# A change to a kernel

A Trainium2 kernel in Tile. Each change is traced through the code before it is run; then its result is given, and at the end why.

## The inputs

From the reference program:

~~~python
kernel_name = 'mk_cond_resid_d1_seqx_r2_c37050'
_drawn_inputs = setup_inputs
def setup_inputs(seed: int=0):
    np.random.seed(seed)
    _w = jnp.asarray
    def _rec_inputs():
        import jax
        import jax.numpy as jnp
        _rk = jax.random.key(seed)
        x = 7.22e-05 + 1 * jax.random.normal(jax.random.fold_in(_rk, 1), (8, 512, 1024), jnp.float32)
        _lenS = 512 - jax.random.randint(jax.random.fold_in(_rk, 7), (8,), 0, max(1, 512 // 4) + 1, jnp.int32)
        _lenS2 = 512 - jax.random.randint(jax.random.fold_in(_rk, 8), (8,), 0, max(1, 512 // 4) + 1, jnp.int32)
        cond_2048 = jax.random.bernoulli(jax.random.fold_in(_rk, 11), 0.5063, (8, 1024)).astype(jnp.float32)
        return (x, cond_2048)
    x, cond_2048 = _rec_inputs()
    def _L0_cond_setup():
        import jax, jax.numpy as jnp
        import numpy as np
        NH = 8
        NEG = -1e+30
        key = jax.random.key(seed)
        k1, k2, k3, k4 = jax.random.split(key, 4)
        B, D, T = (4, 512, 1024)
        x = jax.random.normal(k1, (B, D, T), dtype=jnp.float32)
        mask = jax.random.randint(k2, (B, T), 0, 2).astype(jnp.float32)
        lim = float(np.sqrt(6.0 / (D + D)))
        Wq = jax.random.uniform(k3, (D, D), dtype=jnp.float32, minval=-lim, maxval=lim)
        Wo = jax.random.uniform(k4, (D, D), dtype=jnp.float32, minval=-lim, maxval=lim)
        return {'x': x, 'mask': mask, 'Wq': Wq, 'Wo': Wo}
    _L0_cond_all = _L0_cond_setup()
    _L0_cond_in = {k: v for k, v in _L0_cond_all.items() if k in ('Wq', 'Wo')}
    del _L0_cond_all
    return {'x': x, 'cond_2048': cond_2048, 'L0_cond_Wq': _L0_cond_in['Wq'], 'L0_cond_Wo': _L0_cond_in['Wo']}
def setup_inputs(seed=0):
    import zlib
    import numpy as np
    out = dict(_drawn_inputs(seed))
    spreads = {}
    factors = {}
    for name, (base, spread) in spreads.items():
        noise = np.random.default_rng([zlib.crc32(name.encode()), seed]).standard_normal(out[name].shape)
        drawn = base * np.exp(spread * noise) if base else spread * noise
        out[name] = jnp.asarray(drawn.astype(out[name].dtype))
    for name, factor in factors.items():
        out[name] = (out[name] * factor).astype(out[name].dtype)
    return out
~~~

## The kernel

This version passes the check below. Parts that the changes do not touch are left out, as marked.

~~~python
import math
from collections import defaultdict, deque
from contextlib import ExitStack
import concourse.bass as bass
import concourse.tile as tile
from concourse import mybir
from concourse.masks import make_identity
from concourse._compat import with_exitstack
F32 = mybir.dt.float32
I32 = mybir.dt.int32
AF = mybir.ActivationFunctionType
ALU = mybir.AluOpType
# ... lines 13 to 18 left out
Q = 32
# ... lines 20 to 23 left out
def attention_of_all_tokens(ctx, tc, x, mask, out, ident, wqT, woT):
    nc = tc.nc
    B, D, T = x.shape
    P = 128
    DK = D // NH
    SCALE = 1.0 / math.sqrt(DK)
    ND = D // P
    NT = T // P
    NB = 512
    NN = T // NB
    G = NB // P
    A = P // Q
    sb = ctx.enter_context(tc.tile_pool(name="gsb", bufs=2))
    ps = ctx.enter_context(tc.tile_pool(name="gps", bufs=2, space=PSUM))
    dr = ctx.enter_context(tc.tile_pool(name="gdr", bufs=2, space=DRAM))
    def bank(name):
        return ps.tile([P, NB], F32, tag="t", name=name, bufs=4)
    xs, cqs, ncs, npens = {}, {}, {}, {}
    def load_batch(b):
        xs[b] = []
        for c in range(ND):
            xt = sb.tile([P, T], F32, tag="x", name=f"x_{b}_{c}", bufs=ND)
            nc.sync.dma_start(xt, x[b, c * P : (c + 1) * P, :])
            xs[b].append(xt)
    def load_mask(b):
# ... lines 49 to 58 left out
        npen = sb.tile([P, T], F32, tag="npen", name=f"npen_{b}")
# ... lines 60 to 63 left out
    def prep_tasks(b, pr):
        nm = f"{b}_{pr}"
        qT = sb.tile([P, T], F32, tag="qT", name=f"qT_{nm}", bufs=1)
        def project(n):
            cols = slice(n * NB, (n + 1) * NB)
            pq = bank(f"pq_{nm}_{n}")
            for dc in range(ND):
                nc.tensor.matmul(
                    pq,
                    wqT[:, dc, pr * P : (pr + 1) * P],
                    xs[b][dc][:, cols],
                    start=(dc == 0),
                    stop=(dc == ND - 1),
                )
            nc.scalar.copy(qT[:, cols], pq)
            if n < NN - 1:
                return
            for h in range(2):
                rows = slice(h * DK, (h + 1) * DK)
                q2 = sb.tile([P, T], F32, tag="q2", name=f"q2_{nm}_{h}", bufs=3)
                nc.sync.dma_start(q2[0:DK, :], qT[rows, :])
                nc.sync.dma_start(q2[DK:P, 0:NB], qT[rows, NB:T])
                nc.sync.dma_start(q2[DK:P, NB:T], qT[rows, 0:NB])
                k2 = sb.tile([P, NB], F32, tag="k2", name=f"k2_{nm}_{h}", bufs=3)
                nc.gpsimd.tensor_tensor(k2, q2[:, 0:NB], ncs[b], ALU.mult)
                q2s[b, pr, h], k2s[b, pr, h] = q2, k2
        def values():
            v = sb.tile([P, T], F32, tag="v", name=f"v_{nm}", bufs=1)
# ... lines 92 to 94 left out
            vds[b, pr] = dr.tile([P, T], F32, tag="vd", name=f"vd_{nm}", bufs=3)
            nc.sync.dma_start(vds[b, pr], v)
        return [lambda n=n: project(n) for n in range(NN)] + [values]
    vds = {}
    def spread(b, pr, h):
        if (b, pr) not in vds:
            return
        v4 = sb.tile([P, DK, T // Q], F32, tag="v4", name=f"v4_{b}_{pr}_{h}", bufs=2)
# ... lines 103 to 109 left out
    def scores(u):
        b, pr, h, c = u
        nm = "%d_%d_%d_%d" % u
        q2, k2 = q2s[b, pr, h], k2s[b, pr, h]
        s = ps.tile([P, T], F32, tag="s", name=f"s_{nm}")
        for r in range(2):
            at = (c * P + r * NB) % T
# ... lines 117 to 123 left out
        if c == 0:
            sums[b, pr, h] = sb.tile([P, NT], F32, tag="sum", name=f"sum_{nm}")
            rs[b, pr, h] = sb.tile([P, T // Q, NT, Q], F32, tag="r", name=f"r_{nm}")
        e = sb.tile([P, T], F32, tag="e", name=f"e_{nm}", bufs=3)
# ... lines 128 to 136 left out
        b, pr, h, c = u
# ... lines 138 to 143 left out
    def shares(head):
        b, pr, h = head
        nm = "%d_%d_%d" % head
        ri = ris.pop(head)
        pt = bank(f"pr_{nm}")
        nc.tensor.transpose(pt[:NT, :P], ri, ident)
        rt = sb.tile([NT, P], F32, tag="rt", name=f"rt_{nm}")
        nc.scalar.copy(rt, pt[:NT, :P])
        row = dr.tile([NT, P], F32, tag="row", name=f"row_{nm}")
        nc.sync.dma_start(row, rt)
        if h == 0:
            rbs[b, pr] = sb.tile([P, T], F32, tag="rb", name=f"rb_{nm}", bufs=1)
# ... lines 156 to 159 left out
    def attend(head, part):
        b, pr, h = head
        nm = "%d_%d_%d" % head
        v4, r = v4s[head], rs[head]
        if part == 0:
            avs[head] = [bank(f"av_{nm}_{a}") for a in range(A)]
        av = avs[head]
        for g in range(part * A // 2, (part + 1) * A // 2):
            for t in range(NT):
                m = t % 2
                for a in range(A):
                    nc.tensor.matmul(
                        av[a][m * DK : (m + 1) * DK, 0 : NT * Q],
# ... lines 173 to 180 left out
        if h == 0:
            tes[b, pr] = [
                sb.tile([P, NT, A, Q], F32, tag=f"te{m}", name=f"te{m}_{nm}", bufs=1)
                for m in range(2)
            ]
            cTs[b, pr] = [
                sb.tile([P, NB], F32, tag="cT", name=f"cT_{nm}_{n}", bufs=10) for n in range(NN)
            ]
        te = tes[b, pr]
        for a in range(A):
            for m in range(2):
                nc.scalar.copy(
                    te[m][rows, :, a, :],
                    av[a][m * DK : (m + 1) * DK, 0 : NT * Q].rearrange("p (c j) -> p c j", j=Q),
# ... lines 195 to 207 left out
    def output(b, ec, n):
        nm = f"{b}_{ec}_{n}"
# ... lines 210 to 212 left out
        po = bank(f"po_{nm}")
# ... lines 214 to 222 left out
        nc.scalar.copy(o, po)
# ... lines 224 to 228 left out
    with tc.manual_schedule():
# ... lines 230 to 236 left out
        for i in range(len(heads) + 1):
            head = heads[i] if i < len(heads) else None
            before = heads[i - 1] if i else None
            if head:
                b, pr, h = head
                if h == 0:
                    nxt = order.index((b, pr)) + 1
                    if nxt < len(order):
                        preps.extend(prep_tasks(*order[nxt]))
# ... lines 246 to 270 left out
def attention_of_kept_tokens(ctx, tc, x, mask, wq, wo, out, ident, wqT, woT, verdict, flag):
    nc = tc.nc
    B, D, T = x.shape
    P = 128
    DK = D // NH
    SCALE = 1.0 / math.sqrt(DK)
    ND = D // P
    NT = T // P
    NB = 512
    NN = T // NB
    G = NB // P
    A = P // Q
    NQ = 4
    NC = -(-LONG // P)
    LAST = NC - 1
    LP = LAST * P
# ... lines 287 to 291 left out
    def fit_to(n):
        nonlocal NK, KH, END
        NK, KH, END = n, n // 2, n - LP
        assert max(Q, END) in (Q, DK)
        sizes[:] = [P] * LAST + [END]
        places[:] = [slice(END + c * P, END + (c + 1) * P) for c in range(LAST)] + [slice(0, END)]
    sb = ctx.enter_context(tc.tile_pool(name="fsb", bufs=2))
    ps = ctx.enter_context(tc.tile_pool(name="fps", bufs=2, space=PSUM))
    dr = ctx.enter_context(tc.tile_pool(name="fdr", bufs=2, space=DRAM))
    keep = ctx.enter_context(tc.tile_pool(name="keep", bufs=1))
    quadrant = keep.tile([P, A], F32, name="quadrant")
    within = keep.tile([P, Q], F32, name="within")
    key = keep.tile([P, NC], F32, name="key")
    kept = keep.tile([P, B], F32, name="kept")
    origin = keep.tile([P, B, NT], I32, name="origin")
    placed = keep.tile([P, B, NT], F32, name="placed")
    block_origin = keep.tile([P, NT], I32, name="block_origin")
    pads = keep.tile([P, B, NC], F32, name="pads")
    pens = keep.tile([P, B, NC], F32, name="pens")
    blanks = keep.tile([P, B, NC], F32, name="blanks")
    low = keep.tile([P, 2, LAST], F32, name="low")
    lowest = keep.tile([P, DK], F32, name="lowest")
    sums = [keep.tile([P, 2, NC], F32, name=f"sums_{i}") for i in range(2)]
    ris = [keep.tile([P, Q], F32, name=f"ris_{i}") for i in range(2)]
    homes = [keep.tile([B * NT, P], F32, name=f"home_{i}") for i in range(2)]
    seen = {}
    ranks = dr.tile([B * NT, P], F32, name="ranks", bufs=1)
    rows_of_x = [dr.tile([T + 1, D], F32, name=f"xd_{b}", bufs=1) for b in range(B)]
    def bank(name, tag="t"):
        return ps.tile([P, NB], F32, tag=tag, name=name, bufs=2)
    weights = {}
    xs, xbars, xmeans, xins, xcs, searches = {}, {}, {}, {}, {}, {}
    stores = [[], []]
    def load_piece(b, r, d, queue=None):
        if r == 0 and d == 0:
            xs[b] = []
        if d == 0:
            xs[b].append(sb.tile([P, ND, NB], F32, tag="x", name=f"x_{b}_{r}", bufs=NN))
        rows = x[b, d * P : (d + 1) * P, r * NB : (r + 1) * NB]
        (queue or nc.sync).dma_start(xs[b][r][:, d, :], rows)
# ... lines 332 to 338 stand in the diff
        nc.vector.transpose(
            xt.rearrange("p k (d f) -> p k d f", d=ND),
            xs[0][r][:, :, at : at + n].rearrange("p d (k t) -> p k d t", t=Q),
        )
        for a in range(A):
            rows = rows_of_x[0][:T, a * P : (a + 1) * P]
            to = rows.rearrange("(a k t) c -> a t k c", a=A, t=Q)[i]
            (nc.sync, nc.gpsimd)[a % 2].dma_start(to, xt[a * Q : (a + 1) * Q, :, :])
    def turn(b, i):
        n = T // NQ
        r, at = divmod(i * n, NB)
        xt = sb.tile([P, n // Q, P], F32, tag="xt", name=f"xt_{b}_{i}", bufs=2)
        nc.vector.transpose(
            xt.rearrange("p k (d f) -> p k d f", d=ND),
            xs[b][r][:, :, at : at + n].rearrange("p d (k t) -> p k d t", t=Q),
        )
        def store():
            for a in range(A):
                rows = rows_of_x[b][:T, a * P : (a + 1) * P]
# ... lines 358 to 361 left out
                nc.sync.dma_start(to, xt[a * Q : (a + 1) * Q, :, :])
        stores[1].append(store)
    def end_rows(b, queue=None):
        (queue or nc.gpsimd).dma_start(rows_of_x[b][T : T + 1, :], seen["zero"])
    def add_features(b, i):
        r, d = divmod(i, ND)
        if i == 0:
            xbars[b] = (sb if b else keep).tile([P, ND, NN], F32, tag=f"xbar_{min(b, 1)}", name=f"xbar_{b}")
        junk = sb.tile([P, NB], F32, tag="junka", name=f"junka_{b}_{i}", bufs=1)
        nc.scalar.activation(junk, xs[b][r][:, d, :], AF.Copy, accum_out=xbars[b][:, d, r : r + 1])
# ... lines 372 to 381 left out
    def place_ranks(b):
        rank = sb.tile([P, T], F32, tag="rank", name=f"rank_{b}", bufs=1)
# ... lines 384 to 386 left out
        else:
            source = keep.tile([P, NC], I32, name="source_0")
        searches[b] = rank, found, source
    def load_ranks(b, queue=None):
# ... lines 391 to 395 left out
    def search(b, i):
        rank, found, source = searches[b]
        junk = sb.tile([P, T], F32, tag="junk", name=f"junk_{b}_{i}", bufs=1)
        col = slice(i, i + 1)
        n = T - i * P
# ... lines 401 to 404 left out
    def gather(b, i):
# ... lines 406 to 408 left out
        xin = sb.tile([P, D], F32, tag="xin", name=f"xin_{b}_{i}", bufs=NC)
# ... lines 410 to 416 left out
    def collect(b, i, tag="t", copy=None):
        n = sizes[i]
        xin = xins[b][i]
        pt = bank(f"xc_{b}_{i}", tag)
        for d in range(ND):
            nc.tensor.transpose(
                pt[:, d * n : (d + 1) * n], xin[:n, d * P : (d + 1) * P], ident[:n, :n]
            )
        (copy or nc.vector.tensor_copy)(
            xcs[b][:, :, i * P : i * P + n],
            pt[:, : ND * n].rearrange("p (d n) -> p d n", d=ND),
        )
    def put_mean(b):
        xcs[b] = sb.tile([P, ND, NK + 1], F32, tag="xc", name=f"xc_{b}", bufs=2)
        pm = bank(f"mean_{b}")
        for d in range(ND):
            nc.tensor.matmul(
                pm[d * Q : (d + 1) * Q, :A], within, xmeans[b][:, d, :], start=True, stop=True
            )
# ... lines 436 to 447 stand in the diff
        for hf in range(2):
            n = KH + hf
            for d in range(ND):
                nc.tensor.matmul(
                    pqs[pair][hf][:, :n],
                    wqT[:, d, pr * P : (pr + 1) * P],
                    xcs[b][:, d, hf * KH : hf * KH + n],
                    start=(d == 0),
# ... lines 456 to 465 stand in the diff
                hf = r ^ cross
                n = KH + hf
                for h in range(2):
                    at = pr * P + h * DK
                    mm = nc.tensor.matmul(
                        pqs[pair][hf][heads[h], :n],
                        wqT[rows, d, at : at + DK],
                        xcs[b][rows, d, hf * KH : hf * KH + n],
                        start=(not cross and d == 0),
                        stop=(cross == 1 and d == ND - 1),
                    )
                    if cross:
                        pass_gate(mm)
        if cross:
            take_queries(pair)
    def take_queries(pair):
        b, pr = pair
        qT = qTs[pair]
        lo, hi = pqs.pop(pair)
        note(nc.scalar.copy(qT[:, :KH], lo[:, :KH]))
# ... lines 486 to 491 left out
        qms[pair] = sb.tile([P, 1], F32, tag="qm", name=f"qm_{b}_{pr}", bufs=4)
        nc.vector.tensor_copy(qms[pair], hi[:, KH : KH + 1])
    def turn_values(pair):
# ... lines 495 to 497 left out
        pts = [bank(f"v_{nm}_{h}") for h in range(2)]
# ... lines 499 to 516 left out
    def square(pair):
        sq = sb.tile([P, NC, P], F32, tag="sq", name="sq_%d_%d" % pair, bufs=1)
        nc.scalar.activation(sq, vs[pair], AF.Square)
        return sq
    def top_of(pair, sq):
        nm = "%d_%d" % pair
        lengths = sb.tile([P, 2 * NC], F32, tag="len", name=f"len_{nm}")
        nc.vector.tensor_reduce(
            lengths,
            sq.rearrange("p c (h d) -> p (c h) d", h=2),
            axis=AX.X,
            op=ALU.add,
        )
        tops[pair] = sb.tile([P, 1], F32, tag="top", name=f"top_{nm}")
        nc.vector.tensor_reduce(tops[pair], lengths, axis=AX.X, op=ALU.max)
    def bias_of(pair):
        b, pr = pair
        nm = f"{b}_{pr}"
        top = tops.pop(pair)
        pts = [bank(f"top_{nm}_{r}") for r in range(2)]
# ... lines 537 to 553 left out
    def blank_share(pair):
        b, pr = pair
        nm = f"{b}_{pr}"
# ... lines 557 to 566 left out
    def open_slot():
        gate[0] = reader[0] or reader[1]
        reader[0] = None
# ... lines 570 to 573 left out
    def scores(pair, c):
        qT, nm = qTs[pair], "%d_%d_%d" % (*pair, c)
        acc = sums[pair[1] % 2]
        if c < LAST:
            e = sb.tile([P, 2, 2, KH], F32, tag="e", name=f"e_{nm}", bufs=4)
            s = [ps.tile([P, 2, NB], F32, tag="s", name=f"s_{nm}_{h}") for h in range(2)]
            for hf in range(2):
                for h in range(2):
                    for r in range(2):
                        to = slice(r * DK, (r + 1) * DK)
                        at = c * P + r * DK
                        nc.tensor.matmul(
                            s[h][to, hf, :KH],
                            qT[heads[h], at : at + DK],
                            qT[heads[h], hf * KH : (hf + 1) * KH],
# ... lines 589 to 592 left out
        else:
            e = sb.tile([P, 2, KH], F32, tag="el", name=f"el_{nm}")
            s = ps.tile([P, 2, NB], F32, tag="s", name=f"s_{nm}")
            for h in range(2):
                for hf in range(2):
                    to = slice(hf * DK, (hf + 1) * DK)
                    nc.tensor.matmul(
                        s[to, h, :KH],
                        qT[heads[h], LP : LP + DK],
                        qT[heads[h], hf * KH : (hf + 1) * KH],
# ... lines 603 to 618 left out
    def weigh(pair, c, cross):
# ... lines 620 to 622 left out
        if c == 0 and first:
            avs[pair] = [bank("av_%d_%d_%d" % (*pair, hf), "av") for hf in range(2)]
        for r in range(2):
            rows = slice(r * DK, (r + 1) * DK)
            hf = r ^ cross
            for h in range(2):
                mm = nc.tensor.matmul(
                    avs[pair][hf][heads[h], :KH],
                    v[rows, c, heads[h]],
                    e[rows, h, hf, :] if c < LAST else e[rows, h, :],
                    start=(c == 0 and first),
                    stop=(c == LAST),
                )
                pass_gate(mm)
    def weigh_behind(pair, before, c):
        cross = c in (2, 4)
        if c == 0:
            if before:
                weigh(before, LAST - 1, cross)
                weigh(before, LAST, cross)
            return
        if c > 1:
            weigh(pair, c - 2, cross)
        weigh(pair, c - 1, cross)
# ... lines 647 to 649 left out
    def end_values(pair):
        cT = place_contexts(pair)
        for hf, av in enumerate(avs.pop(pair)):
            read = nc.scalar.copy(cT[:, hf * KH : (hf + 1) * KH], av[:, :KH])
        note(read)
    def end_values_last(pair):
        cT = place_contexts(pair)
        for hf, av in enumerate(avs.pop(pair)):
            if hf:
                sum_last(pair)
            cols = slice(hf * KH, (hf + 1) * KH)
            nc.vector.tensor_tensor(cT[:, cols], av[:, :KH], rbs[pair][:, cols], ALU.mult)
# ... lines 662 to 666 left out
    def spread(pair, inv):
        rb = rbs[pair] = sb.tile([P, W], F32, tag="rb", name="rb_%d_%d" % pair)
        for at, n in ((0, LAST), (LAST, 1)):
            pt = bank("rb_%d_%d" % (pair[1], at))
            for i in range(n):
                for h in range(2):
                    nc.tensor.matmul(
                        pt[h * DK : (h + 1) * DK, i * P : (i + 1) * P],
# ... lines 675 to 679 left out
            note(nc.scalar.copy(rb[:, at * P : (at + n) * P], pt[:, : n * P]))
    def inverses(pair):
        b, pr = pair
# ... lines 683 to 686 left out
        nc.vector.tensor_tensor(low, low, acc[:, :, :LAST], ALU.min)
        nc.vector.tensor_scalar(acc[:, :, :LAST], acc[:, :, :LAST], TINY, None, ALU.max)
        inv = ri[:, : 2 * NC].rearrange("p (h c) -> p h c", h=2)
        nc.vector.reciprocal(inv[:, :, :LAST], acc[:, :, :LAST])
        nc.vector.tensor_copy(inv[:, :, LAST], acc[:, :, LAST])
        return inv
    def invert(pair):
        b, pr = pair
        inverses(pair)
        ri = ris[pr % 2]
        rt = sb.tile([P, Q], F32, tag="rt", name=f"rt_{b}_{pr}")
        nc.vector.transpose(rt, ri)
        row = dr.tile([2, NC, A, Q], F32, tag="row", name=f"row_{b}_{pr}")
# ... lines 700 to 704 left out
    def load_inverses(pair):
        b, pr = pair
        row = inverted.pop(pair)
        rb = sb.tile([P, W], F32, tag="rb", name=f"rb_{b}_{pr}")
# ... lines 709 to 726 left out
    ods, gs, wholes, pos, inverted = {}, {}, {}, {}, {}
    def place_outputs(b):
        if b not in ods:
            ods[b] = dr.tile([NK, D], F32, tag="od", name=f"od_{b}")
        return ods[b]
    def output(b, i, k=0, of=1):
        n = max(Q, sizes[i])
        parts = P // n
        w = D // parts
        if k == 0:
            pos[b, i] = sb.tile([P, D], F32, tag="oc", name=f"oc_{b}_{i}", bufs=NC)
        oc = pos[b, i]
        cols = slice(k * w // of, (k + 1) * w // of)
        po = bank(f"po_{b}_{i}_{k}")
        for pr in range(ND):
# ... lines 742 to 749 left out
        note(nc.scalar.copy(oc[:, cols], po[:, cols]))
# ... lines 751 to 758 left out
    def last_products(b, i, prs, po):
        n = max(Q, sizes[i])
        for pr in prs:
            first, last = pr == prs[0], pr == prs[-1]
            if i < LAST:
# ... lines 764 to 768 left out
            w = D * n // P
# ... lines 770 to 777 left out
    def width(i):
        return D * max(Q, sizes[i]) // P
    def begin_output(b, i):
        po = bank(f"pa_{b}_{i}")
        last_products(b, i, range(ND - 1), po)
        pa = sb.tile([P, D], F32, tag="xin", name=f"pa_{b}_{i}", bufs=NC)
        note(nc.scalar.copy(pa[:, : width(i)], po[:, : width(i)]))
        partials[i] = pa
    def end_output(b, i, tag):
        n, w = max(Q, sizes[i]), width(i)
        od = place_outputs(b)
        po = bank(f"po_{b}_{i}", tag)
        last_products(b, i, [ND - 1], po)
        oc = sb.tile([P, D], F32, tag="oc", name=f"oc_{b}_{i}", bufs=NC)
        nc.vector.tensor_tensor(oc[:, :w], po[:, :w], partials[i][:, :w], ALU.add)
        if i < LAST:
# ... lines 794 to 797 left out
                od[places[i], j * w : (j + 1) * w], oc[j * n : j * n + sizes[i], :w]
            )
    def place_blocks():
        for a in range(A):
            for j in range(A):
                nc.gpsimd.tensor_copy(
                    block_origin[a * Q : (a + 1) * Q, j::A],
                    placed[j * Q : (j + 1) * Q, 0, a * (NT // A) : (a + 1) * (NT // A)],
                )
    def in_blocks(t):
        return t.rearrange("(k f) (a n) -> a f k n", f=Q, a=A)
    def load_rows(b, i):
        g = sb.tile([P, D], F32, tag="g", name=f"g_{b}_{i}", bufs=NT)
        if b:
            nc.sync.dma_start(g, rows_of_x[b][i * P : (i + 1) * P, :])
        else:
            rows = rows_of_x[b][:T, :].rearrange("(a n) c -> a n c", a=A)
            for a in range(A):
                nc.sync.dma_start(g[a * Q : (a + 1) * Q, :], rows[a, i * Q : (i + 1) * Q, :])
# ... lines 817 to 823 stand in the diff
            gs.pop((b, i)).rearrange("p (a d f) -> p a d f", a=A, d=ND),
        )
        n = NT if b + 3 < B else G
        if (i + 1) % n == 0:
            cols = slice((i + 1 - n) * Q, (i + 1) * Q)
            def store(a):
                nc.sync.dma_start(
                    in_blocks(out[b])[a][:, :, cols], whole[a * Q : (a + 1) * Q, :, cols]
                )
            stores[0].extend(lambda a=a: store(a) for a in range(A))
    def fetch_last(b):
        for i in range(NT):
            tag, bufs = ("xin", NC) if i < NC else ("g", NT)
            g = sb.tile([P, D], F32, tag=tag, name=f"g_{b}_{i}", bufs=bufs)
            rows = min(NK, END + (i + 1) * P)
            nc.gpsimd.indirect_dma_start(
                out=g,
                out_offset=None,
                in_=ods[b][0:rows, :],
                in_offset=bass.IndirectOffsetOnAxis(ap=origin[:, b, i : i + 1], axis=0),
# ... lines 844 to 855 left out
    def finish_tokens(b, i):
        r, at = divmod(i * P, NB)
        xr = xs[b][r][:, :, at : at + P]
        pt = bank(f"o_{b}_{i}", ("t", "av")[i % 2])
        for d in range(ND):
            cols = slice(d * P, (d + 1) * P)
            nc.tensor.transpose(pt[:, cols], gs[b, i][:, cols], ident)
        nc.vector.tensor_tensor(xr, pt.rearrange("p (d t) -> p d t", d=ND), xr, ALU.add)
        nc.scalar.dma_start(
            out[b, :, i * P : (i + 1) * P].rearrange("(d p) t -> p d t", d=ND), xr
        )
    def issue_stores(n=1):
        for store in stores[1]:
            store()
        stores[1] = stores[0][:n]
        stores[0] = stores[0][n:]
    pairs = [(b, pr) for b in range(B) for pr in range(ND)]
    def load_weights(w, nm, queue=None):
        ws = []
        for e in range(ND):
            t = sb.tile([P, D], F32, tag="g", name=f"{nm}_{e}", bufs=NT)
# ... lines 877 to 882 stand in the diff
            for k in range(ND):
                at = k * P + d * Q
                nc.tensor.matmul(
                    pt[k * Q : (k + 1) * Q, e * P : (e + 1) * P],
                    weights["wq"][e][:, at : at + Q],
                    ident,
                    start=True,
# ... lines 890 to 897 stand in the diff
            )
        nc.scalar.copy(
            woT[:, d, :].rearrange("p (a d f) -> p a d f", a=A, d=ND),
            pt.rearrange("p (d a f) -> p a d f", a=A, d=ND),
        )
    def early():
        BC = B * NT
        mrow = keep.tile([BC, P], F32, name="mrow")
        nc.sync.dma_start(mrow, mask.rearrange("b (c p) -> (b c) p", p=P))
        for r in range(NN):
            for d in range(ND):
                load_piece(0, r, d)
        weights["wq"] = load_weights(wq, "wq")
        seen["zero"] = keep.tile([1, D], F32, name="zero")
        nc.gpsimd.memset(seen["zero"], 0.0)
        end_rows(0, nc.scalar)
        make_identity(nc, ident)
        ones = keep.tile([P, P], F32, name="ones")
        nc.gpsimd.memset(ones, 1.0)
        upto = keep.tile([P, P], F32, name="upto")
        before = keep.tile([BC, B, NT], F32, name="before")
        same = keep.tile([BC, B], F32, name="same")
# ... lines 920 to 939 left out
        totals = keep.tile([BC, 2], F32, name="totals")
        spread = keep.tile([BC, 2, P], F32, name="spread")
        odd = keep.tile([BC, P], F32, name="odd")
# ... lines 943 to 947 left out
        pt = bank("mcol_t")
        nc.tensor.transpose(pt[:, :BC], mrow, ident[:BC, :BC])
        mcol = keep.tile([P, BC], F32, name="mcol")
        nc.scalar.copy(mcol, pt[:, :BC])
        pr = bank("rank_t")
# ... lines 953 to 956 left out
        pk = bank("kept_t", "av")
        nc.tensor.matmul(pk[:, 0:B], spread[:, 0, :], same, start=True, stop=True)
        nc.tensor.matmul(pk[:, B : B + 1], spread[:, 1, :], ones[:BC, 0:1], start=True, stop=True)
        rank = keep.tile([BC, P], F32, name="rank_row")
        nc.scalar.copy(rank, pr[:BC, :P])
        nc.vector.tensor_copy(kept, pk[:, 0:B])
        most = keep.tile([P, 2], F32, name="most")
        nc.vector.tensor_scalar(most[:, 1:2], pk[:, B : B + 1], float(T), None, ALU.mult)
        place_ranks(0)
        for r in range(NN):
            pt = bank(f"rank_{r}")
            for i in range(G):
                chunk = r * G + i
                nc.tensor.matmul(
                    pt[:, i * P : (i + 1) * P],
                    ident[:BC, chunk : chunk + 1].to_broadcast([BC, P]),
                    rank,
                    start=True,
                    stop=True,
                )
            nc.scalar.copy(searches[0][0][:, r * NB : (r + 1) * NB], pt)
        nc.vector.tensor_scalar(key[DK:P, LAST:NC], key[DK:P, LAST:NC], float(-DK), None, ALU.add)
        nc.vector.tensor_reduce(most[:, 0:1], kept, axis=AX.X, op=ALU.max)
        nc.vector.tensor_tensor(most[:, 0:1], most[:, 0:1], most[:, 1:2], ALU.add)
        nc.vector.tensor_scalar(verdict, most[:, 0:1], float(2 * T), None, ALU.min)
        nc.vector.memset(low, 1.0)
        nc.vector.memset(lowest, 1.0)
        nc.vector.memset(flag, 1)
        for i in range(NN * ND):
# ... lines 986 to 991 stand in the diff
            turn_keys(i, ("av", "t")[i % 2])
        for b in range(B):
            nc.vector.tensor_scalar(pads[:, b, :], key, kept[:, b : b + 1], None, ALU.is_ge)
        nc.vector.tensor_scalar(pens, pads, NEG, None, ALU.mult)
        seen.update(totals=totals, spread=spread, mcol=mcol, upto=upto, before=before)
    def load_mixed():
        BC = B * NT
        mids = slice(NT, (B - 1) * NT)
        by_rows = mask.rearrange("b (c p) -> b c p", p=P)
        by_blocks = mask[1 : B - 1].rearrange("b (a c q) -> a b c q", a=A, q=Q)
        mixed = seen["mixed"] = keep.tile([BC, P], F32, tag="mixed", name="mixed")
        nc.sync.dma_start(mixed[:NT, :], by_rows[0])
        nc.sync.dma_start(mixed[(B - 1) * NT :, :], by_rows[B - 1])
        for a in range(A):
            nc.sync.dma_start(mixed[mids, a * Q : (a + 1) * Q], by_blocks[a])
    def turn_mixed():
        BC = B * NT
        mixed, totals, spread, mcol = (seen[k] for k in ("mixed", "totals", "spread", "mcol"))
        pt = bank("mixed_t")
        nc.tensor.transpose(pt[:, :BC], mixed, ident[:BC, :BC])
        nc.scalar.copy(mcol, pt[:, :BC])
        nc.vector.tensor_reduce(totals[:, 0:1], mixed, axis=AX.X, op=ALU.add)
        nc.vector.tensor_copy(spread[:, 0, :], totals[:, 0:1].to_broadcast([BC, P]))
    def rank_mixed():
        BC = B * NT
        pr = bank("rank_mixed_t")
        nc.tensor.matmul(pr[:BC, :P], seen["mcol"], seen["upto"], start=True, stop=False)
        nc.tensor.matmul(
            pr[:BC, :P],
            seen["before"].rearrange("p b c -> p (b c)"),
            seen["spread"][:, 0, :],
# ... lines 1023 to 1025 left out
        rank = seen["rank"] = keep.tile([BC, P], F32, tag="mixed_rank", name="mixed_rank")
        note(nc.scalar.copy(rank, pr[:BC, :P]))
        nc.sync.dma_start(ranks, rank)
    def count_blanks():
        for c in range(LAST):
            nc.vector.tensor_scalar(blanks[:, :, c], kept, -1.0, float(NK), ALU.mult, ALU.add)
        nc.vector.tensor_scalar(
            blanks[:DK, :, LAST], kept[:DK, :], -1.0, float(KH), ALU.mult, ALU.add
        )
        nc.vector.tensor_scalar(blanks[:DK, :, LAST], blanks[:DK, :, LAST], 0.0, None, ALU.max)
        nc.vector.tensor_scalar(
            blanks[DK:P, :, LAST], kept[DK:P, :], -1.0, float(NK), ALU.mult, ALU.add
        )
        nc.vector.tensor_scalar(
            blanks[DK:P, :, LAST], blanks[DK:P, :, LAST], float(KH), None, ALU.min
        )
    def place_all():
        BC = B * NT
        mrow, rank = seen["mixed"], seen["rank"]
        home, wrap = homes
        nc.vector.tensor_scalar(home, rank, float(-NK), None, ALU.add)
        nc.vector.tensor_tensor(home, home, mrow, ALU.mult)
        nc.vector.tensor_scalar(home, home, float(NK - 1 + END), None, ALU.add)
        nc.vector.tensor_scalar(wrap, home, float(NK), float(-NK), ALU.is_ge, ALU.mult)
        nc.vector.tensor_tensor(home, home, wrap, ALU.add)
    def turn_places():
        BC = B * NT
        pt = bank("home_t")
        nc.tensor.transpose(pt[:, :BC], homes[0], ident[:BC, :BC])
        nc.vector.tensor_copy(placed, pt[:, :BC].rearrange("p (b c) -> p b c", c=NT))
        nc.vector.tensor_copy(origin, placed)
    def plan():
        todo = defaultdict(list)
        held = {}
        def put(b, pr, c, task, *args, rank=0):
            todo[b, pr, c].append((rank, task, args))
        def squares(pair):
            held[pair] = square(pair)
        def bias_and_share(pair):
            bias_of(pair)
# ... lines 1066 to 1081 stand in the diff
            else:
# ... lines 1083 to 1089 stand in the diff
                    loads = [(b, 0, i) for i in range(4)]
                    loads += [(b, 1, 0), (b, 1, 2), (b, 1, 4), (b, 2, 0)]
                    turns = [(b, 1, 1), (b, 2, 1), (b, 2, 3), (b, 3, 1)]
                    feats = [(b, 1, 1), (b, 1, 4), (b, 2, 1), (b, 2, 4), (b, 2, 4)]
                    feats += [(b, 3, 1), (b, 3, 4), (b, 3, 4)]
                for i in range(NN * A):
                    put(*loads[i], load_piece, n, i // A, i % A)
                put(b, 2, 0, load_ranks, n)
                finds = takes = [(b + 1, 0, i) for i in range(NC)]
                means, mean = (b + 1, 0, 1), (b + 1, 0, 3)
                turned = [(b + 1, 1, 3)] * 2 + [(b + 1, 2, 3)] * 2 + [(b + 1, 1, 3)]
# ... lines 1101 to 1107 stand in the diff
                put(*turned[i], collect, n, i, rank=7 if i in (0, 2) else 7.2)
            put(*means, mean_of, n)
            put(*mean, put_mean, n, rank=6.5)
        for b in range(B - 1):
            nxt = b + 1
            if b < B - 3:
                for i in range(LAST - 1):
                    put(nxt, i + 1, 3, output, b, i, rank=7.1)
                put(nxt, 3, 3, output, b, LAST, rank=7.3)
                put(nxt + 1, 0, 3, output, b, LAST - 1, rank=7.1)
                after = [(nxt + 1, i // NC, i % NC) for i in range(4 * NC)]
                firsts, slots = after[3:], after[6:]
                ends = [(2, 0), (2, 3), (2, 3), (2, 4), (3, 0), (3, 3), (3, 3), (3, 3)]
                ends = [(nxt + 1, *at) for at in ends]
            elif b == B - 3:
# ... lines 1123 to 1130 stand in the diff
                    put(nxt, 1, 3, output, b, i, rank=7.1)
                firsts = [(nxt, 1 + i // NC, i % NC) for i in range(NT)]
                slots = [(2, 1), (2, 1), (2, 2), (2, 3), (2, 4), (3, 0), (3, 0), (3, 1)]
                slots = [(nxt, *at) for at in slots]
                ends = [(nxt, 3, c) for c in (0, 0, 3, 3, 3, 3, 3, 3)]
            for i in range(NT):
                put(*firsts[i], load_rows, b, i, rank=1)
                put(*slots[i], fetch, b, i, rank=3)
            for i, at in enumerate(ends):
                put(*at, finish_blocks, b, i, rank=(2, 2, 2, 7.15, 4.5)[at[2]])
# ... lines 1141 to 1155 stand in the diff
        fit_to(n)
        ods.clear()
        begun.clear()
        reader[:] = None, None
        mean_of(0)
        for i in range(NC):
            gather(0, i)
        count_blanks()
        end_rows(1)
        for r in range(NN):
            for d in range(ND):
# ... lines 1167 to 1178 stand in the diff
        settled = defaultdict(list)
        for p in range(len(pairs) - 2):
            settled[p + 1, LAST].append(pairs[p])
        inv = None
        for p, pair in enumerate(pairs):
            b, pr = pair
            before = pairs[p - 1] if p else None
            final = p + 1 == len(pairs)
            for c in range(NC):
# ... lines 1188 to 1194 stand in the diff
                    if final:
                        inv = inverses(before)
                    else:
                        invert(before)
                tasks = sorted(todo[b, pr, c], key=lambda t: t[0])
                for rank, task, args in tasks:
                    if rank < 5:
                        task(*args)
                if final and c == 1:
                    spread(before, inv)
                    contexts(before)
                for rank, task, args in tasks:
                    if rank >= 5:
# ... lines 1208 to 1214 stand in the diff
            issue_stores()
        last = pairs[-1]
        open_slot()
        weigh_behind(None, last, 0)
        spread(last, inverses(last))
        begin_output(B - 1, LAST - 1)
        end_values_last(last)
        for j, i in enumerate((LAST, 0, 1, 2, 3)):
            end_output(B - 1, i, ("t", "av")[j % 2])
        worst = sb.tile([P, 2], F32, tag="worst", name="worst")
        nc.vector.tensor_reduce(
            worst[:, 0:1], low.rearrange("p h c -> p (h c)"), axis=AX.X, op=ALU.min
        )
        nc.vector.tensor_reduce(worst[:, 1:2], lowest, axis=AX.X, op=ALU.min)
        nc.vector.tensor_tensor(worst[:, 0:1], worst[:, 0:1], worst[:, 1:2], ALU.min)
        pt = bank("worst_t")
        nc.tensor.transpose(pt[:1, :P], worst[:, 0:1], ident)
        one = sb.tile([1, 1], F32, tag="one", name="one")
        nc.vector.tensor_reduce(one, pt[:1, :P], axis=AX.X, op=ALU.min)
# ... lines 1234 to 1240 left out
def turn_all_weights(ctx, tc, weights, ident):
    nc = tc.nc
    P, ND, D = weights[0][1].shape
    sb = ctx.enter_context(tc.tile_pool(name="wsb", bufs=2 * ND))
    ps = ctx.enter_context(tc.tile_pool(name="wps", bufs=2, space=PSUM))
    for k, (w, wT) in enumerate(weights):
        rows = []
        for e in range(ND):
            t = sb.tile([P, D], F32, tag="w", name=f"w_{k}_{e}")
            nc.sync.dma_start(t, w[e * P : (e + 1) * P, :])
            rows.append(t)
        for d in range(ND):
            pt = ps.tile([P, D], F32, tag="wt", name=f"wt_{k}_{d}")
            for e in range(ND):
                nc.tensor.transpose(
                    pt[:, e * P : (e + 1) * P], rows[e][:, d * P : (d + 1) * P], ident
                )
            nc.scalar.copy(wT[:, d, :], pt)
@with_exitstack
def kernel_body(
# ... lines 1261 to 1265 left out
    wo: bass.AP,
    out: bass.AP,
):
    nc = tc.nc
    B, D, T = x.shape
    P = 128
    ND = D // P
    const = ctx.enter_context(tc.tile_pool(name="const", bufs=1))
    ident = const.tile([P, P], F32, name="ident")
    wqT = const.tile([P, ND, D], F32, name="wqT")
    woT = const.tile([P, ND, D], F32, name="woT")
    verdict = const.tile([P, 1], I32, name="verdict")
    flag = const.tile([1, 1], I32, name="flag")
    with ExitStack() as pools:
        early, late = attention_of_kept_tokens(
            pools, tc, x, mask, wq, wo, out, ident, wqT, woT, verdict, flag
# ... lines 1282 to 1284 left out
        fit = nc.values_load(verdict[0:1, 0:1], min_val=0, max_val=2 * T)
# ... lines 1286 to 1293 left out
    with tc.If(again > 0):
        turn_all_weights(tc, [(wq, wqT), (wo, woT)], ident)
# ... lines 1296 to 1298 left out
def kernel(**inputs):
# ... lines 1300 to 1306 left out
    for name in _INS:
        a = _np.ascontiguousarray(inputs[name])
        arrays[f"in_{name}_dram"] = a
        args.append(nc.dram_tensor(f"in_{name}_dram", a.shape, _mybir.dt.from_np(a.dtype), kind="ExternalInput").ap())
    for i, (shape, dtype) in enumerate(_OUTS):
        dt = _mybir.dt.from_np(_np.dtype(dtype))
        args.append(nc.dram_tensor(f"out_{i}_dram", shape, dt, kind="ExternalOutput").ap())
# ... lines 1314 to 1318 left out
~~~

## The check

Each version is built for the chip and then run in the instruction-level simulator with its race detector on. The run must end, and the outputs must be finite and agree with the reference within bounds. A version can fail by a data race, a semaphore race, a deadlock, NaN or inf, wrong values, a read of memory that it has not written, or a refusal by the build. The simulator fills memory that was never written with NaN and refuses most reads of bytes that still belong to an earlier tile. Tile gives a tile its slot at its first write; tiles of one tag take their slots in the order in which the code first writes them, while other ready work may be reordered; a deadlock over slots is found when the kernel is built.

## Change 1, to the kernel above

~~~diff
--- before.py
+++ after.py
@@ -332,7 +332,7 @@
     def turn_first(i):
         n = T // NQ
         if i == 0:
-            seen["xt"] = sb.tile([P, D // Q, T // A], F32, tag="whole", name="xt_0", bufs=2)
+            seen["xt"] = sb.tile([P, D // Q, T // A], F32, tag="whole", name="xt_0", bufs=1)
         xt = seen["xt"].rearrange("p k n -> p (k n)").rearrange("p (k c) -> p k c", c=P)
         xt = xt[:, i * n // Q : (i + 1) * n // Q, :]
         r, at = divmod(i * n, NB)
@@ -436,12 +436,12 @@
         nc.vector.tensor_scalar(xcs[b][:, :, NK], pm[:, :A], 1.0 / T, None, ALU.mult)
     qTs, qms, vs, tops, biases, shares = {}, {}, {}, {}, {}, {}
     pqs = {}
-    def place_queries(pair):
+    def place_queries(pair, tag="t"):
         b, pr = pair
         span = max(Q, END)
         n = NK + -(-(W - NK) // span) * span
         qTs[pair] = sb.tile([P, n], F32, tag="qT", name=f"qT_{b}_{pr}", bufs=2)
-        pqs[pair] = [bank(f"pq_{b}_{pr}_{hf}") for hf in range(2)]
+        pqs[pair] = [bank(f"pq_{b}_{pr}_{hf}", tag) for hf in range(2)]
     def project_first(pair):
         b, pr = pair
         place_queries(pair)
@@ -456,10 +456,10 @@
                     stop=(d == ND - 1),
                 )
         take_queries(pair)
-    def project(pair, cross):
+    def project(pair, cross, tag="t"):
         b, pr = pair
         if not cross:
-            place_queries(pair)
+            place_queries(pair, tag)
         for d in range(ND):
             for r in range(2):
                 rows = slice(r * DK, (r + 1) * DK)
@@ -817,7 +817,7 @@
         gs[b, i] = g
     def finish_blocks(b, i):
         if i == 0:
-            wholes[b] = sb.tile([P, D // Q, T // A], F32, tag="whole", name=f"whole_{b}", bufs=2)
+            wholes[b] = sb.tile([P, D // Q, T // A], F32, tag="whole", name=f"whole_{b}", bufs=1)
         whole = wholes[b]
         nc.vector.transpose(
             whole.rearrange("p (d a) n -> p a d n", a=A)[:, :, :, i * Q : (i + 1) * Q],
@@ -877,6 +877,11 @@
             (queue or nc.sync).dma_start(t, w[e * P : (e + 1) * P, :])
             ws.append(t)
         return ws
+    def load_outputs():
+        t = keep.tile([P, ND, D], F32, name="wo")
+        for e in range(ND):
+            nc.sync.dma_start(t[:, e, :], wo[e * P : (e + 1) * P, :])
+        return [t[:, e, :] for e in range(ND)]
     def turn_keys(d, tag="t"):
         pt = bank(f"wq_t{d}", tag)
         for e in range(ND):
@@ -890,8 +895,8 @@
                     stop=True,
                 )
         nc.scalar.copy(wqT[:, d, :], pt)
-    def turn_outputs(d):
-        pt = bank(f"wo_t{d}")
+    def turn_outputs(d, tag):
+        pt = bank(f"wo_t{d}", tag)
         for e in range(ND):
             nc.tensor.transpose(
                 pt[:, e * P : (e + 1) * P], weights["wo"][e][:, d * P : (d + 1) * P], ident
@@ -986,6 +991,7 @@
             add_features(0, i)
         for i in range(NQ):
             turn_first(i)
+        weights["wo"] = load_outputs()
         for i in range(NC):
             search(0, i)
         for i in range(ND):
@@ -1066,16 +1072,17 @@
             blank_share(pair)
         for p, (b, pr) in enumerate(pairs[:-1]):
             ahead = pairs[p + 1]
-            put(b, pr, 1, project, ahead, 1, rank=5)
+            if p:
+                put(b, pr, 1, project, ahead, 1, rank=5)
             put(b, pr, 2, turn_values, ahead, rank=5)
             put(b, pr, 3, squares, ahead, rank=0)
             put(b, pr, 4, lambda pair: top_of(pair, held.pop(pair)), ahead, rank=0)
             put(b, pr, 4, bias_and_share, ahead, rank=4)
         for n in range(1, B):
             if n == 1:
-                turns = [(0, 0, 2), (0, 0, 4), (0, 1, 0), (0, 1, 1)]
-                finds = [(0, 1, 3), (0, 1, 4), (0, 2, 0), (0, 2, 1), (0, 2, 1)]
-                feats = [(0, 0, c) for c in (2, 3, 4)] + [(0, 1, c) for c in range(NC)]
+                turns = [(0, 0, 0), (0, 0, 1), (0, 0, 3), (0, 0, 4)]
+                finds = [(0, 1, 0), (0, 1, 3), (0, 1, 3), (0, 1, 4), (0, 2, 0)]
+                feats = [None] * (ND + 2) + [(0, 0, 4), (0, 1, 0)]
                 takes = finds
                 means, mean = (0, 2, 1), (0, 2, 3)
                 turned = [(0, 2, 3)] * NC
@@ -1083,7 +1090,7 @@
                 b = n - 2
                 if n == 2:
                     loads = [(0, 1, i) for i in range(NC)] + [(0, 2, i) for i in range(3)]
-                    turns = [(0, 2, 1), (0, 2, 4), (0, 3, 1), (0, 3, 3)]
+                    turns = [(0, 2, 3), (0, 2, 4), (0, 3, 1), (0, 3, 3)]
                     feats = [(0, 2, 3)] * 2 + [(0, 2, 4)] * 2
                     feats += [(0, 3, 0), (0, 3, 1), (0, 3, 2), (0, 3, 4)]
                 else:
@@ -1101,7 +1108,8 @@
             for i in range(NQ):
                 put(*turns[i], turn, n, i, rank=7.15 if turns[i][2] == LAST - 1 else 1)
             for i in range(NN * ND):
-                put(*feats[i], add_features, n, i, rank=1)
+                if feats[i]:
+                    put(*feats[i], add_features, n, i, rank=1)
             for i in range(NC):
                 put(*finds[i], search, n, i)
                 put(*takes[i], gather, n, i, rank=2)
@@ -1123,8 +1131,8 @@
                 for i, pr in ((0, 1), (1, 2), (LAST, 2), (2, 3), (3, 3)):
                     put(nxt, pr, 3, output, b, i, rank=7.1)
                 firsts = [(nxt, 2 + i // NC, i % NC) for i in range(2, 2 + NT)]
-                slots = [(nxt + 1, 0, i // 2) for i in range(NT)]
-                ends = [(0, 3), (0, 3), (0, 4), (1, 0), (1, 0), (1, 3), (1, 3), (1, 3)]
+                slots = [(nxt, ND - 1, LAST)] * 2 + [(nxt + 1, 0, i // 2) for i in range(NT - 2)]
+                ends = [(0, 3), (0, 3), (1, 0), (1, 0), (1, 3), (1, 3), (1, 3), (1, 3)]
                 ends = [(nxt + 1, *at) for at in ends]
             else:
                 for i in (0, LAST, 1, 2, 3):
@@ -1141,15 +1149,13 @@
         last = B - 1
         for i in (LAST, 0, 1, 2):
             put(last, 3, 3 + (i == 2), begin_output, last, i, rank=7)
-        for d in range(ND):
-            put(0, 3, 3 + d // 2, turn_outputs, d, rank=7)
-        put(0, 0, 3, turn_mixed, rank=7)
-        put(0, 0, 4, rank_mixed, rank=3)
-        put(0, 1, 0, load_ranks, 1)
+        put(0, 0, 1, turn_mixed, rank=7)
+        put(0, 0, 3, rank_mixed, rank=3)
+        put(0, 0, 4, load_ranks, 1)
         put(0, 1, 1, place_all, rank=1)
         put(0, 1, 3, turn_places, rank=7)
         for b in range(2, B):
-            put(0, 2, b % NC, end_rows, b, rank=2)
+            put(0, 3, b % NC, end_rows, b, rank=2)
         put(0, 2, 2, place_blocks, rank=0)
         return todo
     def late(n):
@@ -1167,12 +1173,21 @@
                 load_piece(1, r, d, nc.gpsimd)
         load_mixed()
         put_mean(0)
+        turn_outputs(0, "av")
         for i in range(NC):
-            collect(0, i, ("t", "av")[i % 2], (nc.scalar.copy, None)[i % 2])
-        weights["wo"] = load_weights(wo, "wo", nc.gpsimd)
+            if i < ND - 1:
+                turn_outputs(i + 1, "av")
+            collect(0, i, "t", nc.scalar.copy if i == LAST else None)
         project_first(pairs[0])
+        for i in range(ND):
+            add_features(1, i)
         turn_values(pairs[0])
-        top_of(pairs[0], square(pairs[0]))
+        sq = square(pairs[0])
+        for i in range(ND, ND + 2):
+            add_features(1, i)
+        project(pairs[1], 0, "av")
+        open_slot()
+        top_of(pairs[0], sq)
         bias_of(pairs[0])
         blank_share(pairs[0])
         todo = plan()
@@ -1188,7 +1203,7 @@
                 scores(pair, c)
                 open_slot()
                 if c == 0 and not final:
-                    project(pairs[p + 1], 0)
+                    project(pairs[p + 1], int(p == 0))
                 weigh_behind(pair, before, c)
                 if c == 0 and before:
                     end_values(before)
@@ -1208,7 +1223,7 @@
                         task(*args)
                 for earlier in settled[p, c]:
                     contexts(earlier)
-                issue_stores(1 + (b == B - 1))
+                issue_stores(1 + (p >= len(pairs) - ND - 1))
                 if before in inverted and c == 2:
                     load_inverses(before)
         while stores[0] or stores[1]:
~~~

### Trace

**Step 1. The hunks in order.**
- `turn_first`: tag "whole" goes from 2 slots to 1.
- `place_queries` and `project`: a `tag` argument chooses the PSUM banks.
- `finish_blocks`: "whole" has 1 slot.
- `load_outputs`: a new `keep` tile "wo", [128, 4, 512] F32, filled on sync. `turn_outputs` takes a tag and reads it.
- `early`: calls `load_outputs`.
- `plan`: no cross `project` task for p = 0; new places for batch 1's `turn`, `search`, `add_features`; new turns for batch 2; new `slots` and `ends` for b = 5; `turn_mixed`, `rank_mixed`, `load_ranks`, `end_rows` moved.
- `late`: `turn_outputs` on "av", six `add_features(1, i)`, `project(pairs[1], 0, "av")`, an added `open_slot()`.
- Main loop: `project(pairs[p + 1], int(p == 0))`; two deferred stores per step from p = 27.

**Step 2. Space.** A "whole" tile is 16·256·4 = 16 KiB per partition, and one slot goes. The "wo" tile adds 4·512·4 = 8 KiB. SBUF use falls by 8 KiB. PSUM tags and counts do not change: t 2 banks, av 2, s 2×2, in all 8.

**Step 3. Can one "whole" slot deadlock?** The stores of a whole are deferred, so every `whole_b` store should be issued before `finish_blocks(b+1, 0)`.
- First: `xt_0` has its DMAs issued inside `turn_first`. `whole_0` is first written at (2,2,0).
- Middle: `whole_0` is complete at (2,3,3), p = 11, n = 1. Its first store moves to `stores[1]` there; the four are issued at the ends of (2,3,4), (3,0,0), (3,0,1), (3,0,2). `whole_1` starts at (3,2,0).
- `whole_4`: complete at (6,3,3), p = 27. The new condition is 27 >= 32-4-1, so n = 2: two stores go at the end of (6,3,4) and two at (7,0,0). `whole_5` starts at (7,0,3).
- `whole_5`: i = 3 at (7,1,0) and i = 7 at (7,1,3), four stores each. The last two go at the end of (7,2,0). `whole_6` starts at (7,3,0).

Closed on every trip. Sync is not held from behind at (6,3,4) either: `load_rows(5, 7)` there needs a slot that `finish_blocks(4, 7)` freed at (6,3,3).

**Step 4. The new wo operand.** `load_outputs` writes all four slices `t[:, e, :]` on sync before `late` runs. `turn_outputs` transposes `weights["wo"][e][:, d * P : (d + 1) * P]`, an SBUF [128,128] view, into a PSUM bank, and ScalarE evacuates it to `woT`. The engines are legal. The four calls are `turn_outputs(0)` and `i + 1` for i = 0, 1, 2, so every d is written. The first planned `output` is in batch 1, later.

**Step 5. Who holds the av banks?** Two exist. The four `turn_outputs` tiles are each read at once by `nc.scalar.copy`, so they rotate. `project(pairs[1], 0, "av")` then takes both and holds them until `take_queries`, called from `project(pairs[1], 1)` at (0,0,0). Could `bias_of` or `blank_share` need av in between? `bias_of` shows `bank(f"top_{nm}_{r}")`, tag t; part of `blank_share` is left out. Both run in the steady state at c = 4, where `avs[pair]` owns both av banks from c = 1 to the next pair's `end_values`; an av request there would already be stuck. The `weigh` that allocates for pair 0 comes at c = 1, after the release.

**Step 6. Is the split projection still one complete sum?** For pair 1, cross = 0 runs in `late` and places the banks; cross = 1 runs at (0,0,0) and skips `place_queries`. The task is skipped by `if p:`, so cross = 1 runs once and `pqs.pop` is met once. `start` is true only for cross = 0, d = 0. The Trainium skill's PSUM page says has_written bits change only by TensorE writes, and no other tile has these banks, so the second half accumulates.

**Step 7. Different row tiles in one bank.** With cross = 0, row half 0 writes bank hf 0; with cross = 1, row half 1 writes it. The PSUM page says different row tiles may not access one bank at the same time, so an ordering is needed. `if cross: pass_gate(mm)` ties the cross matmuls to the gate. Is that gate after the first half? The added `open_slot()` follows `project(pairs[1], 0, "av")` and sets `reader[0] = None`, dropping `take_queries`' old note of pair 0. The next `open_slot` follows `scores(pair, 0)`. A PSUM reader of `bias_of` or of `scores` depends on PE work issued after the first half, and the TensorE page says matmuls complete in program order. The bodies of `note` and `pass_gate` are left out, as is the note inside `scores`. On the printed lines the added reset is what this move needs.

A follow-up: for p = 0, c = 1 no longer holds `take_queries`, so does c = 2's crossed `weigh` have a gate? `open_slot` falls back to `reader[1]`. The final pair also runs with no `project` at c = 1, but there `spread` notes a reader.

**Step 8. Banks of tag t.** For p >= 1, `project(.., 0)` holds both t banks from c = 0 until rank 5 of c = 1. Tasks now at (0,1,0) and (0,1,1) below rank 5 are search, gather, add_features, load_piece and `place_all`; none shows a bank. `turn_mixed` at (0,0,1) wants t, but pair 1's projection sits on av and is already consumed. Closed.

**Step 9. Batch 1's inputs.** `load_piece(1, ..)` runs in `late` before `add_features(1, 0..5)`; i = 6, 7 come at (0,0,4) and (0,1,0), and `feats` has 6 + 2 = 8 entries. `mean_of(1)` is at (0,2,1). The turns sit at (0,0,0), (0,0,1), (0,0,3), (0,0,4), each store issued at its step's end, xt having two slots. The "x" tag has two slots: `x_2_0` loads from (0,1,0), after `turn(1, 1)` and features 0 to 3; `x_2_1` loads from (0,1,4), after feature 7.

The gathers start at (0,1,0) rank 2, after all four turn stores and `end_rows(1)`. `search(1, 0)` there follows `load_ranks(1)` at (0,0,4), which follows `rank_mixed` at (0,0,3) with its `dma_start(ranks, rank)`, which follows `turn_mixed` at (0,0,1). `load_mixed` is in `late`. Every producer precedes its reader.

**Step 10. Batch 2 and end_rows.** `end_rows(2)` at (0,3,2) precedes batch 2's first gather at (1,0,0). Turns of batch 2 end at (0,3,3); `x_3` loads start at (1,0,0).

**Step 11. Batch 5's earlier fetches.** Two `fetch` calls move to (6,3,4) rank 3. The outputs of batch 5 end with i = 2, 3 at (6,3,3) rank 7.1, earlier in code, and `load_rows(5, 0)` and `(5, 1)` are at (6,2,2) and (6,2,3). The lines of `output` that store to `od` are left out; a store issued there, or through `stores[1]`, precedes the fetch. `finish_blocks(5, 2)` at (7,1,0) follows its fetch at (7,0,0). List lengths are 2 + 6 = 8 and 8.

**Step 12. Weighing.** No fault is established. The riskiest access is the crossed `project(pairs[1], 1)` into av banks begun before the loop; `pass_gate(mm)`, with the `open_slot()` added after the first half, closes it as far as printed. Next comes the single "whole" slot, closed by `issue_stores(1 + (p >= len(pairs) - ND - 1))`. The forecast is a pass, with leftover doubt in the unseen gate and `output` lines.

Verdict before the run: it passes the check (chance of passing: 84 in 100).

### Result

The version passed the check. It also gave the right result on a Trainium2 chip.

## Why change 1 passed

A near version deadlocked:

~~~text
DeadlockException: Deadlock detected!
Tile g_0_4_2980 (needed by I-2981, InstDMACopy from kernel.py::816) is waiting for a slot of tag 'g' of pool 'fsb' (bufs=8); all of that tag's slots are held by g_0_0_2761, g_0_1_2808, g_0_2_2896, g_0_3_2925, wo_0_228, wo_1_230, wo_2_232, wo_3_234.
Tile v_2_3_1_3274 (needed by I-3276, InstMatmult from kernel.py::504) is waiting for a slot of tag 't' of pool 'fps' (bufs=2); all of that tag's slots are held by pq_2_3_1_3142, v_2_3_0_3273.
If the tiles on a line above must be live at the same time, raise bufs= for their tag or give some of them another tag.
  line 1324, in kernel: with _tile.TileContext(nc) as tc:
~~~

From that version to this one:

~~~diff
--- before.py
+++ after.py
@@ -333,5 +333,5 @@
         n = T // NQ
         if i == 0:
-            seen["xt"] = sb.tile([P, D // Q, T // A], F32, tag="whole", name="xt_0", bufs=2)
+            seen["xt"] = sb.tile([P, D // Q, T // A], F32, tag="whole", name="xt_0", bufs=1)
         xt = seen["xt"].rearrange("p k n -> p (k n)").rearrange("p (k c) -> p k c", c=P)
         xt = xt[:, i * n // Q : (i + 1) * n // Q, :]
@@ -818,5 +818,5 @@
     def finish_blocks(b, i):
         if i == 0:
-            wholes[b] = sb.tile([P, D // Q, T // A], F32, tag="whole", name=f"whole_{b}", bufs=2)
+            wholes[b] = sb.tile([P, D // Q, T // A], F32, tag="whole", name=f"whole_{b}", bufs=1)
         whole = wholes[b]
         nc.vector.transpose(
@@ -878,4 +878,9 @@
             ws.append(t)
         return ws
+    def load_outputs():
+        t = keep.tile([P, ND, D], F32, name="wo")
+        for e in range(ND):
+            nc.sync.dma_start(t[:, e, :], wo[e * P : (e + 1) * P, :])
+        return [t[:, e, :] for e in range(ND)]
     def turn_keys(d, tag="t"):
         pt = bank(f"wq_t{d}", tag)
@@ -987,5 +992,5 @@
         for i in range(NQ):
             turn_first(i)
-        weights["wo"] = load_weights(wo, "wo")
+        weights["wo"] = load_outputs()
         for i in range(NC):
             search(0, i)
@@ -1219,5 +1224,5 @@
                 for earlier in settled[p, c]:
                     contexts(earlier)
-                issue_stores(1 + (b == B - 1))
+                issue_stores(1 + (p >= len(pairs) - ND - 1))
                 if before in inverted and c == 2:
                     load_inverses(before)
~~~

The risk is the lifetime of the loaded `wo` rows: `early` writes them and `late` reads them in `turn_outputs`. `load_outputs` puts them in `keep`, an 8 KiB tile with its own place, so they take nothing from tag "g".

The near version used `load_weights(wo, "wo")` in `early`, on tag "g" with `bufs=NT`, that is 8. Its message lists the slots: four `wo` tiles and `g_0_0` to `g_0_3`, with `g_0_4` waiting. By the plan `load_rows(0, 4)` comes at (2,1,2), while `finish_blocks(0, 0)` pops the first row tile only at (2,2,0). `load_rows(0, 7)`, with rank 1 at (2,2,0), also precedes that pop, which has rank 2, so in the code's order all eight row tiles are loaded first, and four slots remained.

In the printed code all `wo` reads come before the pair loop, yet the message shows those tiles still held when `g_0_4` waits. Likely `late` is built for more than one size, as `fit_to(n)` and `ods.clear()` suggest; the call is left out. The "t" line is likely a consequence.

The kernel before the change loaded `wo` inside `late` and turned it at (0,3,3) and (0,3,4), well before `g_0_0` at (2,0,3).

The deciding rule is in the message: a slot serves no new tile while an earlier one holds it. The simulator and the chip run both passed.

The trace in hindsight. Recounting gives the same numbers: 16 KiB and 8 KiB, p = 27 against 32-4-1, the store steps of `whole_0`, `whole_4` and `whole_5`, and eight entries in each list. The trace's step 4 checked who writes and reads the `wo` tile, but not why it stands in `keep`, so the near version's fault was not weighed. Its step 3 did close the single "whole" slot trip by trip. Steps 5, 7 and 11 rested on left-out lines: `blank_share`, `note` and `pass_gate`, and the stores of `output`. The passing run settles, for the executed paths of this version's built program, that the gate and those stores sufficed.

To carry over. When a load moves from one build phase to an earlier one, find the last reader of its tiles in every later phase, and count the slots of their tag that remain for the other tiles live at once.
